# A change to a kernel

A Trainium2 kernel in raw Bass. Each change is traced through the code before it is run; then its result is given, and at the end why.

## The inputs

From the reference program:

~~~python
kernel_name = 'mk_seq_preln_d1_jaxref_r8_7ce3b1'
~~~

The reference program's inputs, by name, type and shape:

~~~text
L0_attn_x: float32 [4, 1024, 128]
L0_attn_Wqkv: float32 [128, 384]
L0_attn_Wout: float32 [128, 128]
L0_ffn_group_centroids: float32 [8, 128]
L0_ffn_expert_centroids: float32 [32, 128]
L0_ffn_bias: float32 [32]
L0_ffn_wg: float32 [32, 128, 256]
L0_ffn_wu: float32 [32, 128, 256]
L0_ffn_wd: float32 [32, 256, 128]
L0_ffn_sg: float32 [128, 256]
L0_ffn_su: float32 [128, 256]
L0_ffn_sd: float32 [256, 128]
~~~

## The kernel

This version passes the check below. Parts that the changes do not touch are left out, as marked.

~~~python
from collections import namedtuple
from contextlib import ExitStack
import concourse.bass as bass
from concourse import mybir
F32 = mybir.dt.float32
F32R = mybir.dt.float32r
BF16 = mybir.dt.bfloat16
U32 = mybir.dt.uint32
ALU = mybir.AluOpType
ACT = mybir.ActivationFunctionType
AX = mybir.AxisListType
P = 128
# ... lines 13 to 17 left out
Q_HI, Q_MID, Q_LO = slice(0, 7, 3), slice(1, 5, 3), slice(2, 3)
K_HI, K_MID, K_LO = slice(0, 3), slice(3, 5), slice(6, 7)
# ... lines 20 to 22 left out
NE, NGR, TOPG, TOPK = 32, 8, 4, 4
# ... lines 24 to 29 left out
def constants(N, T):
    import numpy as np
    cap = max(1, int(N / NE * TOPK * 1.25))
    p = np.arange(P)
    theta = (1.0 / np.float32(10000.0) ** (np.arange(HALF, dtype=np.float32) / np.float32(HALF))).astype(np.float32)
    pos = (np.arange(N) % T).astype(np.float32)
    freq = (pos[:, None] * theta[None, :]).astype(np.float32)
    per_tile = lambda a: a.reshape(N // P, P, HALF).transpose(1, 0, 2).reshape(P, -1)
    pen = np.zeros((P, N // P), np.float32)
    pen[PEN_ROW::STRIP, ::T // P] = NEG
    kb = np.arange(P)[None, :]
    qb = np.arange(WIN)[:, None]
    comb = np.zeros((P, P), np.float32)
    comb[:WIN] = np.where((kb > qb) & (kb <= qb + WIN), 0.0, NEG)
    head_rows = np.zeros((P, H), np.float32)
    for part in range(3):
        head_rows[WIN + part * H:WIN + (part + 1) * H] = np.eye(H)
    fields = {
        "cos": per_tile(np.cos(freq)),
        "sin": per_tile(np.sin(freq)),
        "pen": pen,
        "ident": np.eye(P),
        "before": (p[:, None] < p[None, :]),
        "maskq": np.where((kb > p[:, None] % WIN) & (kb <= p[:, None] % WIN + WIN), 0.0, NEG),
        "comb": comb,
# ... lines 55 to 61 stand in the diff
        where[name] = (at, a.shape[1])
        at += a.shape[1]
    return np.concatenate([np.asarray(a, np.float32) for a in fields.values()], 1), where, cap
def block_kernel(nc, x, w_qkv, w_out, group_c, expert_c, bias, w_g, w_u, w_d, s_g, s_u, s_d, const, out, where, cap):
    BT, T, D = x.shape
    N = BT * T
    NT = N // P
# ... lines 69 to 89 stand in the diff
        def sem(name):
            return ctx.enter_context(nc.semaphore(name))
# ... lines 92 to 98 stand in the diff
            return cst[:, at:at + n]
        cos = field("cos").rearrange("p (t i) -> p t i", i=HALF)
        sin = field("sin").rearrange("p (t i) -> p t i", i=HALF)
# ... lines 102 to 108 stand in the diff
        before_b = sb("before_b", [P, P], BF16)
        ones_b = sb("ones_b", [P, P], BF16)
        maskq_b = sb("maskq_b", [P, P], BF16)
        comb_st = sb("comb_st", [P, H, P], BF16)
        comb_mv = sb("comb_mv", [P, 2, P], BF16)
        cent = sb("cent", [NGR + NE, D])
        cent_sq = sb("cent_sq", [NGR + NE, D])
        cent_n = sb("cent_n", [NGR + NE, 4])
        centT = sb("centT", [P, NGR + NE])
        bias_b = sb("bias_b", [P, NE])
# ... lines 119 to 143 left out
        on = sb("on", [P, 2, D])
        oT = sb("oT", [P, 2, P])
        xfe = sb("xfe", [P, 2, TOPK, ROW])
# ... lines 147 to 157 left out
        ed4 = sb("ed4", [P, 2, TOPK])
        ex4 = sb("ex4", [P, 2, TOPK])
        exs = sb("exs", [P, 2, 1])
        exr = sb("exr", [P, 1])
        oh = sb("oh", [P, TOPK, NE])
        msel = sb("msel", [P, 2, NE], BF16)
        macc = sb("macc", [P, 2, NE], BF16)
        ohp = sb("ohp", [P, TOPK, NE])
        posk = sb("posk", [P, TOPK])
        keep = sb("keep", [P, TOPK])
        slotf = sb("slotf", [P, TOPK])
        slotf2 = sb("slotf2", [P, TOPK])
        sidx = sb("sidx", [P, 2, TOPK], U32)
        sgw = sb("sgw", [P, FF])
        suw = sb("suw", [P, FF])
        sdw = sb("sdw", [P, 2, D])
        wgu = sb("wgu", [P, 2, 2, FF])
        wdn = sb("wdn", [P, 2, 2, D])
        sact = sb("sact", [P, 2, 2, 512])
        fill = sb("fill", [P, ST, ROW])
        xg = sb("xg", [P, 2, ST, ROW])
        wgu_parts = sb("wgu_parts", [P, 2, 2, 2, FF], F32R)
# ... lines 180 to 189 stand in the diff
        v_prev split_hi split_rest split_mid split_lo qkT_done qT_evac kT_evac k_prev p1_scores p1_reduced negm mT_done mT_evac
# ... lines 191 to 204 stand in the diff
        def hold(eng):
            eng.nop(nofuse=True)
        def attention_steps(eng, step):
            FIRST = 6
            LAST = FIRST + (NT - 1 - FIRST) // 2 * 2
            def straight(tau):
                step(tau, *[tile_of((tau - k) // 2, (tau - k) % 2) if 0 <= tau - k < NT else None
                            for k in range(-1, 5)])
            for tau in range(-1, FIRST):
                straight(tau)
            with eng.Fori(0, (LAST - FIRST) // 2) as i:
# ... lines 216 to 218 left out
            for tau in range(LAST, NT + 4):
                straight(tau)
        def lagged_steps(eng, step, count, ahead):
# ... lines 222 to 228 left out
            with eng.Fori(0, (LAST - FIRST) // 2) as i:
# ... lines 230 to 239 left out
        def _(sp):
            sp.dma_start(cst[:, :], const).then_inc(S.const_loaded, 16)
            sp.dma_start(x_all[:, 0:4, :], x_v[:, 0:4, :]).then_inc(S.x_first, 16)
            sp.wait_ge(S.wqkv_loaded, 16)
            sp.dma_start(x_all[:, 4:NT, :], x_v[:, 4:NT, :]).then_inc(S.x_loaded, 16)
            sp.dma_start(sgw[:, :], s_g).then_inc(S.w_loaded, 16)
            sp.dma_start(suw[:, :], s_u).then_inc(S.w_loaded, 16)
            sp.dma_start(sdw[:, :, :], s_d.rearrange("(c p) n -> p c n", c=2)).then_inc(S.w_loaded, 16)
            def load_wgu(e, c):
                sp.dma_start(wgu[:, c, 0], w_g[e]).then_inc(wgu_arrived[c], 16)
                sp.dma_start(wgu[:, c, 1], w_u[e]).then_inc(wgu_arrived[c], 16)
            def load_wdn(e, c):
# ... lines 252 to 263 stand in the diff
            for b in range(2):
                sp.wait_ge(dispatched[b], 16 * TOPK * (NT // 2))
            for e in range(2):
                load_slots(e, e)
            def reload(e, c):
                sp.wait_ge(S.xgT_done, 2 * (e - 1))
                sp.wait_ge(S.ypair_ready, e - 1)
                load_slots(e, c)
                sp.wait_ge(S.wgu_lo, e - 1)
                load_wgu(e, c)
            def reload_down(e, c):
                sp.wait_ge(S.down_done, e - 1)
                load_wdn(e, c)
            reload(2, 0)
            with sp.Fori(0, (NE - 4) // 2) as i:
                for k in (3, 4):
                    reload(2 * i + k, k % 2)
                    reload_down(2 * i + (k - 1), (k - 1) % 2)
            reload(NE - 1, 1)
            reload_down(NE - 2, 0)
# ... lines 284 to 300 stand in the diff
            g.memset(mhalf[:, :], -0.5).then_inc(S.cent_len, 1)
            g.memset(qk[:, :, :, :, :, :], 0.0).then_inc(S.fills, 1)
            g.memset(v_cur[:, :, :, :], 0.0).then_inc(S.fills, 1)
            g.memset(v_mix[:, :, :, :], 0.0).then_inc(S.fills, 1)
            pool.wait_ge(S.fills, 3)
            g.memset(qk[:, :, 0, :, 7, 0:1], 1.0).then_inc(S.fills, 1)
# ... lines 307 to 314 stand in the diff
            pool.wait_ge(S.cent_len, 2)
            g.tensor_tensor(cent_n[:, 2:3], cent_n[:, 1:2], mhalf[0:NGR + NE, 0:1], ALU.pow).then_inc(S.cent_len, 1)
            def step(tau, tn, tf, tp, ts, tw, tr):
                if tf is not None:
                    b = tf.b
                    pool.wait_ge(S.rope_ab, 3 * tf.n + 3)
                    wait(pool, S.split_hi, 2 * (tf.n - 1))
                    wait(pool, S.split_rest, tf.n - 1)
                    g.tensor_tensor(rr[:, b], ra[:, :], rb[:, :], ALU.add).then_inc(S.rope_r, 1)
                if tr is not None:
                    pool.wait_ge(S.xfT_evac, tr.n + 1)
                    hold(pool)
                    g.tensor_copy(xfT_all[:, bass.ts(tr.n, P)], xfT[:, tr.b]).then_inc(S.xfT_kept, 1)
# ... lines 328 to 336 left out
                    g.tensor_tensor(pout[:, c, lo:hi], pin[:, c, lo:hi], mhalf[:, lo:hi], ALU.pow)\
                     .then_inc(S.pow_done, 1)
                if tf is not None:
                    pool.wait_ge(S.split_mid, 2 * tf.n + 2)
                    r = r1[:, :].rearrange("p (w h d) -> p w h d", w=2, h=H)
                    g.tensor_tensor(qk[:, tf.b, 0, :, 2, :], r[:, 0], qk[:, tf.b, 0, :, 4, :], ALU.subtract)\
                     .then_inc(S.split_lo, 1)
                    g.tensor_tensor(qk[:, tf.b, 1, :, 6, :], r[:, 1], qk[:, tf.b, 1, :, 4, :], ALU.subtract)\
                     .then_inc(S.split_lo, 1)
# ... lines 346 to 352 stand in the diff
                        pool.wait_ge(S.filled, 16 * NE)
                    pool.wait_ge(S.slot_ready, tr.n + 1)
# ... lines 355 to 360 stand in the diff
                            out=slots_d, out_offset=bass.IndirectOffsetOnAxis(ap=sidx[:, tr.b, k:k + 1], axis=0),
# ... lines 362 to 395 stand in the diff
            act.dma_start(cent[0:NGR, :], group_c).then_inc(S.cent_loaded, 16)
            act.dma_start(cent[NGR:NGR + NE, :], expert_c).then_inc(S.cent_loaded, 16)
            act.dma_start(wqkv[:, :], w_qkv).then_inc(S.wqkv_loaded, 16)
            act.dma_start(wout[:, :], w_out).then_inc(S.attn_w_loaded, 16)
            act.dma_start(bias_b[:, :], bias.rearrange("(o e) -> o e", o=1).broadcast_to([P, NE]))\
               .then_inc(S.attn_w_loaded, 16)
            act.wait_ge(S.cent_loaded, 32)
            a.activation(cent_sq[:, :], cent[:, :], ACT.Square, accum_out=cent_n[:, 0:1]).then_inc(S.cent_sum, 1)
            act.wait_ge(S.const_loaded, 16)
            a.copy(comb_st[0:WIN], field("comb")[0:WIN].unsqueeze(1).broadcast_to([WIN, H, P])).then_inc(S.comb_cast, 1)
            a.copy(comb_st[WIN:WIN + 3 * H], field("head_rows")[WIN:WIN + 3 * H].unsqueeze(2)
                   .broadcast_to([3 * H, H, P])).then_inc(S.comb_cast, 1)
            def step(tau, tn, tf, tp, ts, tw, tr):
                def high_parts(w):
                    if tf is not None:
# ... lines 411 to 415 left out
                        a.copy(qk[:, tf.b, w, :, (Q_HI, K_HI)[w], :],
                               rr[:, tf.b, w * D:(w + 1) * D].rearrange("p (h d) -> p h d", h=H)
                               .unsqueeze(2).broadcast_to([P, H, 3, DH])).then_inc(S.split_hi, 1)
                def exponentials(u):
                    if ts is not None:
                        wait(act, S.pv_done, ts.n - 1)
                        act.wait_ge(S.p2_scores, NU * ts.n + (u + 1))
                        a.activation(pt[:, ts.b, u], bank[2 + u % 2][:, :], ACT.Exp, scale=QK_SCALE)\
                         .then_inc(S.exp_done, 1)
                if tr is not None:
# ... lines 426 to 428 left out
                    a.copy(xfT[:, tr.b], bank[4][:, 3 * D:3 * D + P]).then_inc(S.xfT_evac, 1)
                if tf is not None:
                    act.wait_ge(S.xnT_done, tf.n + 1)
                    wait(act, S.qkv_done, tf.n - 1)
                    a.copy(xnT[:, tf.b], bank[3][:, 2 * P:3 * P]).then_inc(S.xnT_evac, 1)
                if tp is not None:
# ... lines 435 to 437 left out
                    a.copy(kT[:, tp.b, :, WIN:SPAN], bank[6][:, :].bitcast(BF16).rearrange("p (g t) -> p g t", g=NG))\
                     .then_inc(S.kT_evac, 1)
                if tr is not None:
                    act.wait_ge(S.xf_ready, tr.n + 1)
                    a.copy(xfe[:, tr.b, 1:TOPK, 0:D], xfe[:, tr.b, 0:1, 0:D].broadcast_to([P, TOPK - 1, D]))\
                     .then_inc(S.xf_copied, 1)
                if tw is not None:
                    act.wait_ge(S.oT_done, tw.n + 1)
                    wait(act, S.wout_done, tw.n - 1)
                    a.copy(oT[:, tw.b], bank[3][:, 0:P]).then_inc(S.oT_evac, 1)
# ... lines 448 to 451 left out
                if tr is not None:
                    act.wait_ge(S.route, 12 * tr.n + 10)
                    wait(act, S.gate_done, 2 * (tr.n - 1))
                    a.activation(ex4[:, tr.b], ed4[:, tr.b], ACT.Exp, accum_out=exs[:, tr.b]).then_inc(S.gate_exp, 1)
                exponentials(2)
                exponentials(3)
                if ts is not None:
                    act.wait_ge(S.pv_done, ts.n + 1)
                    wait(act, S.pvT_done, ts.n - 1)
                    a.copy(pvT[:, ts.b], bank[7][:, :]).then_inc(S.pv_evac, 1)
                if tf is not None:
# ... lines 463 to 467 left out
                    a.copy(v_cur[:, b, :, 0:DH], v).then_inc(S.v_evac, 1)
                    a.copy(v_mix[WIN:P, b, :, 0:DH], v[0:WIN]).then_inc(S.v_evac, 1)
                    if not isinstance(tf.n, int) or tf.n:
                        act.wait_ge(S.v_evac, 2 * tf.n)
                        a.copy(v_mix[0:WIN, b, :, 0:DH], v_cur[WIN:P, 1 - b, :, 0:DH]).then_inc(S.v_prev, 1)
                if tp is not None:
                    act.wait_ge(S.mT_done, tp.n + 1)
                    wait(act, S.p2_scores, NU * (tp.n - 1))
                    a.copy(comb_mv[WIN:WIN + 3 * H, tp.b, :], bank[1][:, :].bitcast(BF16)[0:3 * H, 0:P])\
                     .then_inc(S.mT_evac, 1)
                if tf is not None:
                    wait(act, S.p2_scores, NU * (tf.n - 1))
                    act.wait_ge(S.qkT_done, 2 * tf.n + 1)
                    a.copy(qT[:, tf.b], bank[5][:, :].bitcast(BF16).rearrange("p (g t) -> p g t", g=NG))\
# ... lines 482 to 489 left out
            shared_steps(shared_step, 0, SHARED_EARLY)
            def expert_step(en, e, ed):
                def silu(ch):
                    for h in range(2):
                        act.wait_ge(S.gu_done, 8 * e.n + (4 * ch + 2 * h + 1))
                        a.activation(hact[:, e.b, h, ch * CH:(ch + 1) * CH], bank[2 + h][:, 0:CH], ACT.Silu)\
                         .then_inc(S.h_act, 1)
                if en is not None:
                    act.wait_ge(wgu_arrived[en.b], 32 * (en.half + 1))
                    wait(act, S.gu_done, 8 * (en.n - 1))
                    a.copy(wgu_parts[:, en.b, 0], wgu[:, en.b]).then_inc(S.wgu_hi, 1)
                if e is not None:
                    wait(act, S.down_done, e.n - 1)
                    silu(0)
# ... lines 504 to 521 stand in the diff
            pe.wait_ge(S.casts, 7)
            pe.wait_ge(S.wqkv_loaded, 16)
            pe.wait_ge(S.attn_w_loaded, 16 * 2)
            def step(tau, tn, tf, tp, ts, tw, tr):
                def first_scores(u):
                    s, g4 = u % NS, u // NS * 4
                    bk = bank[u % 2]
                    wait(pe, S.p1_reduced, NU * tp.n + (u - 1) if not isinstance(tp.n, int) or tp.n else u - 1)
                    if u == 1:
                        wait(pe, S.mT_evac, tp.n)
                    mm(bk[:, :].rearrange("p (c j) -> p c j", c=4), ident_b[:, :],
                       maskq_b[:, :].unsqueeze(1).broadcast_to([P, 4, P]), start=True, stop=False,
                       skip_group_check=True)
                    rows = slice(STRIP * s, STRIP * (s + 1))
# ... lines 536 to 542 left out
                def second_scores(u):
# ... lines 544 to 549 left out
                    rows = slice(STRIP * s, STRIP * (s + 1))
# ... lines 551 to 578 left out
                if tr is not None:
                    pe.wait_ge(S.xf_ready, tr.n + 1)
                    pe.wait_ge(S.v_evac, min(2 * (tr.n + 4), 2 * NT) if isinstance(tr.n, int) else 2 * (tr.n + 4))
                    nc.tensor.transpose(bank[4][:, 3 * D:3 * D + P], xfe[:, tr.b, 0, 0:D], ident[:, :])\
# ... lines 583 to 590 left out
                if tr is not None:
                    pe.wait_ge(S.xfT_evac, tr.n + 1)
                    pe.wait_ge(S.pv_evac, min(tr.n + 2, NT) if isinstance(tr.n, int) else tr.n + 2)
# ... lines 594 to 647 left out
                if tr is not None:
                    pe.wait_ge(S.sel_ready, tr.n + 1)
                    wait(pe, S.acc_ready, tr.n)
                    pe.wait_ge(S.kT_evac, min(tr.n + 4, NT) if isinstance(tr.n, int) else tr.n + 4)
# ... lines 652 to 661 left out
                if tp is not None:
                    pe.wait_ge(S.p1_reduced, NU * tp.n + NU)
                    pe.wait_ge(S.negm, 4 * tp.n + 4)
                    hold(pe)
# ... lines 666 to 679 left out
            pe.wait_ge(S.mT_evac, NT)
            pe.wait_ge(S.v_evac, 2 * NT)
            pe.wait_ge(S.pos_read, NT)
            pe.wait_ge(S.xfT_kept, NT)
            pe.wait_ge(S.x1_ready, NT)
            def shared_step(m, md):
                if m is not None:
                    for h in range(2):
                        cols = slice(h * P, (h + 1) * P)
                        wait(pe, S.sh_act, 2 * m.n + (h - 1) if not isinstance(m.n, int) or m.n else 0)
                        mm(bank[h][:, :], sgw[:, cols], xfT_all[:, bass.ts(m.n, 512)], start=True, stop=True)\
                          .then_inc(S.sh_gu, 1)
                        wait(pe, S.sh_mul, 2 * m.n + (h - 1) if not isinstance(m.n, int) or m.n else 0)
                        mm(bank[2 + h][:, :], suw[:, cols], xfT_all[:, bass.ts(m.n, 512)], start=True, stop=True)\
                          .then_inc(S.sh_gu, 1)
                if md is not None:
                    pe.wait_ge(S.sh_mul, 2 * md.n + 2)
                    wait(pe, S.sh_added, md.n - 1)
                    for j in range(4):
                        for h in range(2):
                            last = mm(bank[4 + md.b][:, j * D:(j + 1) * D], sact[:, md.b, h, j * P:(j + 1) * P],
                                      sdw[:, h, :], start=(h == 0), stop=(h == 1))
                    last.then_inc(S.sh_down, 1)
            shared_steps(shared_step, 0, SHARED_EARLY)
            pe.wait_ge(S.sh_added, SHARED_EARLY)
            def expert_step(en, e, ed):
                def gate_up(ch):
                    for h in range(2):
                        for w in range(2):
                            wait(pe, (S.h_act, S.h_mul)[w],
                                 4 * e.n + (2 * ch + h - 1) if not isinstance(e.n, int) or e.n else 2 * ch + h - 1)
                            for wp, xp in ((0, 0), (0, 1), (1, 0)):
                                last = mm(bank[2 + 2 * w + h][:, 0:CH],
                                          wgu_parts[:, e.b, wp, w, h * P:(h + 1) * P],
                                          xgT_parts[:, e.b, xp, ch * CH:(ch + 1) * CH],
                                          start=(wp + xp == 0), stop=(wp == 1))
                            last.then_inc(S.gu_done, 1)
                if en is not None:
                    pe.wait_ge(xg_arrived[en.b], 16 * (en.half + 1))
                    wait(pe, S.xgT_lo, 2 * en.n)
                    for j in range(ST):
                        tt = nc.tensor.transpose(bank[j // 4][:, j % 4 * P:(j % 4 + 1) * P], xg[:, en.b, j, 0:D],
                                                 ident[:, :])
                        if j == 3 or j == ST - 1:
                            tt.then_inc(S.xgT_done, 1)
                if e is not None:
                    pe.wait_ge(S.wgu_hi, e.n + 1)
                    pe.wait_ge(S.wgu_lo, e.n + 1)
                    pe.wait_ge(S.xgT_lo, 2 * e.n + 2)
                    gate_up(0)
# ... lines 730 to 736 stand in the diff
                                      hact[:, ed.b, h, j * P:(j + 1) * P], wdn[:, ed.b, h, :],
                                      start=(h == 0), stop=(h == 1))
                    last.then_inc(S.down_done, 1)
                if e is not None:
                    gate_up(1)
            lagged_steps(pe, expert_step, NE, True)
            pe.wait_ge(S.h_act, 4 * NE)
            pe.wait_ge(S.h_mul, 4 * NE)
            shared_steps(shared_step, SHARED_EARLY, N // 512)
        @block.vector
        def _(dve):
# ... lines 748 to 750 left out
            dve.wait_ge(S.const_loaded, 16)
            casts = [
                v.tensor_copy(ident_b[:, :], ident),
                v.tensor_copy(before_b[:, :], field("before")),
                v.tensor_copy(maskq_b[:, :], field("maskq")),
                v.tensor_copy(comb_mv[0:WIN], field("eye2")[0:WIN].unsqueeze(1).broadcast_to([WIN, 2, P])),
                v.tensor_copy(kT[:, 0, :, 0:WIN], pen[:, 0:1].unsqueeze(2).broadcast_to([P, NG, WIN])),
# ... lines 758 to 761 left out
            def step(tau, tn, tf, tp, ts, tw, tr):
# ... lines 763 to 770 left out
                row = lambda t: x_all[:, bass.ds(t.n, 1), :].rearrange("p o d -> p (o d)")
# ... lines 772 to 776 left out
                def over_sums():
                    dve.wait_ge(S.recip, tw.n + 1)
                    wait(dve, S.oT_done, tw.n - 1)
                    v.tensor_tensor(on[:, tw.b].rearrange("p (h d) -> p h d", h=H), pv[:, :, 0:DH],
                                    rec[:, :].unsqueeze(2).broadcast_to([P, H, DH]), ALU.mult).then_inc(S.onorm, 1)
                def add_attention():
                    dve.wait_ge(S.wout_done, tw.n + 1)
                    v.tensor_tensor(row(tw), row(tw), bank[3][:, P:2 * P], ALU.add).then_inc(S.x1_ready, 1)
                def second_stats():
                    dve.wait_ge(S.x1_ready, tw.n + 1)
                    hold(dve)
                    v.bn_stats(st2[:, :], row(tw)).then_inc(S.ln2, 1)
                def second_mean():
                    dve.wait_ge(S.ln2, 6 * tw.n + 1)
                    hold(dve)
                    v.bn_aggr(mv2[:, tw.b], st2[:, :]).then_inc(S.ln2, 1)
                def second_var():
                    dve.wait_ge(S.ln2, 6 * tw.n + 2)
                    v.tensor_scalar(pin[:, tw.b, 1:2], mv2[:, tw.b, 1:2], EPS, None, ALU.add).then_inc(S.ln2, 1)
# ... lines 796 to 798 left out
                def length_b():
                    dve.wait_ge(S.ln2, 6 * tw.n + 4)
                    v.tensor_scalar(ve[:, 1:2], ve[:, 0:1], mv2[:, tw.b, 1:2], float(D), ALU.mult, ALU.mult)\
# ... lines 802 to 805 left out
                def second_norm():
                    dve.wait_ge(S.pow_done, tau + 2)
                    wait(dve, dispatched[tw.b], 16 * TOPK * tw.half)
                    wait(dve, S.xfT_done, tw.n - 1)
                    v.tensor_scalar(xfe[:, tw.b, 0, 0:D], row(tw),
                                    mv2[:, tw.b, 0:1], pout[:, tw.b, 1:2], ALU.subtract, ALU.mult)\
# ... lines 812 to 816 left out
                def first_mean():
                    dve.wait_ge(S.ln1, 3 * tn.n + 1)
                    hold(dve)
                    v.bn_aggr(mv1[:, tn.b], st1[:, :]).then_inc(S.ln1, 1)
                def first_var():
                    dve.wait_ge(S.ln1, 3 * tn.n + 2)
                    v.tensor_scalar(pin[:, tn.b, 0:1], mv1[:, tn.b, 1:2], EPS, None, ALU.add).then_inc(S.ln1, 1)
                def first_norm():
                    dve.wait_ge(S.pow_done, tau + 2)
                    wait(dve, S.xnT_done, tn.n - 1)
                    v.tensor_scalar(xn[:, tn.b], row(tn), mv1[:, tn.b, 0:1], pout[:, tn.b, 0:1], ALU.subtract,
                                    ALU.mult).then_inc(S.xn_ready, 1)
                def rotate(part):
                    z = bank[4][:, 0:2 * D].rearrange("p (h c i) -> p h c i", c=2, i=HALF)
                    zb = rb[:, :].rearrange("p (h c i) -> p h c i", c=2, i=HALF)
                    ct = cos[:, bass.ds(tf.n, 1), :].broadcast_to([P, 4 * H, HALF])
                    stn = sin[:, bass.ds(tf.n, 1), :].broadcast_to([P, 2 * H, HALF])
                    if part == 0:
                        dve.wait_ge(S.qkv_done, tf.n + 1)
                        wait(dve, S.rope_r, tf.n)
                        v.tensor_tensor(ra[:, :].rearrange("p (m i) -> p m i", i=HALF),
                                        bank[4][:, 0:2 * D].rearrange("p (m i) -> p m i", i=HALF), ct,
                                        ALU.mult).then_inc(S.rope_ab, 1)
                    elif part == 1:
                        v.scalar_tensor_tensor(zb[:, :, 0], z[:, :, 1], -1.0, stn, ALU.mult, ALU.mult)\
                         .then_inc(S.rope_ab, 1)
                    else:
                        v.tensor_tensor(zb[:, :, 1], z[:, :, 0], stn, ALU.mult).then_inc(S.rope_ab, 1)
# ... lines 845 to 851 left out
                def middle(w):
                    dve.wait_ge(S.split_rest, tf.n + 1)
                    src = r1[:, w * D:(w + 1) * D].rearrange("p (h d) -> p h d", h=H)
                    v.tensor_copy(qk[:, tf.b, w, :, (Q_MID, K_MID)[w], :],
                                  src.unsqueeze(2).broadcast_to([P, H, 2, DH])).then_inc(S.split_mid, 1)
                def earlier_keys():
                    if not isinstance(tp.n, int) or tp.n:
                        dve.wait_ge(S.kT_evac, tp.n)
                        wait(dve, S.p2_scores, NU * (tp.n - 1))
                        v.tensor_scalar(kT[:, tp.b, :, 0:WIN], kT[:, 1 - tp.b, :, P:SPAN],
                                        pen[:, bass.ds(tp.n, 1)], None, ALU.add).then_inc(S.k_prev, 1)
# ... lines 863 to 868 left out
                def minus_hi():
                    dve.wait_ge(S.p1_reduced, NU * tp.n + NU)
                    wait(dve, S.mT_done, tp.n - 1)
                    v.tensor_scalar(mp[:, tp.b, 0], mx[:, tp.b], -1.0, None, ALU.mult).then_inc(S.negm, 1)
                def minus_rest():
                    dve.wait_ge(S.negm, 4 * tp.n + 1)
                    v.scalar_tensor_tensor(nm[:, :], mx[:, tp.b], -1.0, mp[:, tp.b, 0], ALU.mult,
# ... lines 876 to 882 left out
                def scores():
                    dve.wait_ge(S.router_done, tr.n + 1)
                    v.tensor_scalar(sc[:, :], bank[7][:, 0:NGR + NE], pout[:, tr.b, 2:3], None, ALU.mult)\
                     .then_inc(S.sc_ready, 1)
                def groups_a():
# ... lines 888 to 890 left out
                    v.tensor_tensor(es[:, :], sc[:, NGR:NGR + NE], bias_b[:, :], ALU.add).then_inc(S.route, 1)
                    v.max(gm8[:, :], sc[:, 0:NGR]).then_inc(S.route, 1)
                def groups_b():
                    dve.wait_ge(S.route, R * tr.n + 2)
                    hold(dve)
                    v.max_index(gi8[:, :], gm8[:, :], sc[:, 0:NGR]).then_inc(S.route, 1)
                def groups_c():
                    dve.wait_ge(S.route, R * tr.n + 3)
                    v.tensor_tensor(geq[:, :, :], numbers[:, 0:NGR].unsqueeze(2).broadcast_to([P, NGR, TOPG]),
                                    gi8[:, 0:TOPG].unsqueeze(1).broadcast_to([P, NGR, TOPG]), ALU.is_equal)\
                     .then_inc(S.route, 1)
                def groups_d():
                    dve.wait_ge(S.route, R * tr.n + 4)
                    v.tensor_reduce(gsel[:, :], geq[:, :, :], AX.X, ALU.add).then_inc(S.route, 1)
                def masked_a():
                    dve.wait_ge(S.route, R * tr.n + 5)
                    v.tensor_scalar(gpen[:, :], gsel[:, :], 1e9, -1e9, ALU.mult, ALU.add).then_inc(S.route, 1)
                    v.tensor_tensor(by_group(es2[:, :]), by_group(es[:, :]),
                                    gsel[:, :].unsqueeze(2).broadcast_to([P, NGR, EPG]), ALU.mult)\
                     .then_inc(S.route, 1)
                def masked_b():
                    dve.wait_ge(S.route, R * tr.n + 7)
                    v.tensor_tensor(by_group(es[:, :]), by_group(es2[:, :]),
                                    gpen[:, :].unsqueeze(2).broadcast_to([P, NGR, EPG]), ALU.add)\
                     .then_inc(S.route, 1)
                def experts_a():
                    dve.wait_ge(S.route, R * tr.n + 8)
                    hold(dve)
                    v.max(em8[:, :], es[:, :]).then_inc(S.route, 1)
                def experts_b():
                    dve.wait_ge(S.route, R * tr.n + 9)
                    wait(dve, S.gate_exp, tr.n - 1)
                    hold(dve)
                    v.tensor_scalar(ed4[:, tr.b], em8[:, 0:TOPK], em8[:, 0:1], None, ALU.subtract)\
                     .then_inc(S.route, 1)
                    v.max_index(ei8[:, :], em8[:, :], es[:, :]).then_inc(S.route, 1)
                def marks_a():
                    dve.wait_ge(S.route, R * tr.n + 11)
                    v.tensor_tensor(oh[:, :, :], numbers.unsqueeze(1).broadcast_to([P, TOPK, NE]),
                                    ei8[:, 0:TOPK].unsqueeze(2).broadcast_to([P, TOPK, NE]), ALU.is_equal)\
                     .then_inc(S.route, 1)
                def marks_b():
                    dve.wait_ge(S.route, R * tr.n + 12)
                    wait(dve, S.pos_done, tr.n - 1)
                    with nc.allow_low_precision("marks are 0 or 1"):
                        v.tensor_reduce(msel[:, tr.b], oh[:, :, :].rearrange("p k e -> p e k"), AX.X, ALU.add)\
                         .then_inc(S.sel_ready, 1)
                def totals():
                    dve.wait_ge(S.pos_done, tr.n + 1)
                    v.tensor_tensor(macc[:, 1 - tr.b], macc[:, tr.b], msel[:, tr.b], ALU.add).then_inc(S.acc_ready, 1)
                def positions_a():
                    dve.wait_ge(S.pos_done, tr.n + 1)
                    v.tensor_tensor(ohp[:, :, :], oh[:, :, :],
                                    bank[6][:, P:P + NE].unsqueeze(1).broadcast_to([P, TOPK, NE]), ALU.mult)\
                     .then_inc(S.pos_read, 1)
                def positions_b():
                    dve.wait_ge(S.pos_read, tr.n + 1)
                    v.tensor_reduce(posk[:, :], ohp[:, :, :], AX.X, ALU.add).then_inc(S.slots, 1)
                def slots_a():
                    dve.wait_ge(S.slots, 4 * tr.n + 1)
                    v.tensor_scalar(keep[:, :], posk[:, :], float(cap), None, ALU.is_lt).then_inc(S.slots, 1)
                    v.scalar_tensor_tensor(slotf[:, :], ei8[:, 0:TOPK], float(cap), posk[:, :], ALU.mult,
                                           ALU.add).then_inc(S.slots, 1)
                def slots_b():
                    dve.wait_ge(S.slots, 4 * tr.n + 3)
                    v.scalar_tensor_tensor(slotf2[:, :], keep[:, :], -OOB, slotf[:, :], ALU.mult, ALU.add)\
                     .then_inc(S.slots, 1)
                def slots_c():
                    dve.wait_ge(S.slots, 4 * tr.n + 4)
                    wait(dve, dispatched[tr.b], 16 * TOPK * tr.half)
                    v.tensor_scalar(sidx[:, tr.b], slotf2[:, :], OOB, None, ALU.add).then_inc(S.slot_ready, 1)
                def gates_a():
                    dve.wait_ge(S.gate_exp, tr.n + 1)
# ... lines 964 to 971 stand in the diff
                at(tw, weight_sums)
                at(tn, first_stats)
                at(tw, over_sums)
                at(tp, earlier_keys)
                at(tn, first_mean)
                at(tr, scores)
                at(tr, groups_a)
                at(tn, first_var)
                at(tr, groups_b)
# ... lines 981 to 1019 left out
                if isinstance(tau, int) and tau == 0:
                    dve.wait_ge(S.cent_len, 3)
                    v.tensor_scalar(cent_sq[:, :], cent[:, :], cent_n[:, 2:3], None, ALU.mult).then_inc(S.cent_unit, 1)
# ... lines 1023 to 1025 left out
            def shared_step(m, md):
                if m is not None:
                    for h in range(2):
                        dve.wait_ge(S.sh_act, 2 * m.n + (h + 1))
                        dve.wait_ge(S.sh_gu, 4 * m.n + (2 * h + 2))
                        v.tensor_tensor(sact[:, m.b, h], sact[:, m.b, h], bank[2 + h][:, :], ALU.mult)\
                         .then_inc(S.sh_mul, 1)
                if md is not None:
                    dve.wait_ge(S.sh_down, md.n + 1)
                    xs = x_all[:, bass.ds(4 * md.n, 4), :]
# ... lines 1036 to 1056 stand in the diff
                        dve.wait_ge(S.h_act, 4 * e.n + (2 * ch + h + 1))
                        dve.wait_ge(S.gu_done, 8 * e.n + (4 * ch + 2 * h + 2))
                        hs = hact[:, e.b, h, ch * CH:(ch + 1) * CH]
                        v.tensor_tensor(hs, hs, bank[4 + h][:, 0:CH], ALU.mult).then_inc(S.h_mul, 1)
# ... lines 1061 to 1071 stand in the diff
                    for q, (bk, at, to) in enumerate(halves):
                        dve.wait_ge(S.xgT_done, 2 * en.n + (q + 1))
                        v.tensor_copy(hi[:, at:to], bk[:, 0:to - at]).then_inc(S.xgT_hi, 1)
                    for q, (bk, at, to) in enumerate(halves):
                        dve.wait_ge(S.xgT_hi, 2 * en.n + (q + 1))
                        v.tensor_tensor(lo[:, at:to], bk[:, 0:to - at], hi[:, at:to].bitcast(F32), ALU.subtract)\
                         .then_inc(S.xgT_lo, 1)
                if e is not None:
                    times_up(0)
                if en is not None:
                    dve.wait_ge(S.wgu_hi, en.n + 1)
                    v.tensor_tensor(wgu_parts[:, en.b, 1], wgu[:, en.b], wgu_parts[:, en.b, 0].bitcast(F32),
# ... lines 1084 to 1104 stand in the diff
    import numpy as _np
    import concourse.bacc as _bacc
    from concourse import mybir as _mybir
    from concourse.bass_utils import run_bass_kernel_spmd as _run
    nc = _bacc.Bacc("TRN2", target_bir_lowering=False, num_devices=1)
    arrays, args = {}, []
    for name in _INS:
        a = _np.ascontiguousarray(inputs[name])
        arrays[f"in_{name}_dram"] = a
        args.append(nc.dram_tensor(f"in_{name}_dram", a.shape, _mybir.dt.from_np(a.dtype), kind="ExternalInput").ap())
    shape = inputs["L0_attn_x"].shape
    const, where, cap = constants(shape[0] * shape[1], shape[1])
    arrays["constants_dram"] = const
    args.append(nc.dram_tensor("constants_dram", const.shape, _mybir.dt.float32, kind="ExternalInput").ap())
    args.append(nc.dram_tensor("out_0_dram", shape, _mybir.dt.float32, kind="ExternalOutput").ap())
    block_kernel(nc, *args, where, cap)
    r = _run(nc, [arrays], core_ids=[0])
    return r.results[0]["out_0_dram"]
~~~

## The check

Each version is built for the chip and then run in the instruction-level simulator with its race detector on. The run must end, and the outputs must be finite and agree with the reference within bounds. A version can fail by a data race, a semaphore race, a deadlock, NaN or inf, wrong values, a read of memory that it has not written, or a refusal by the build. The simulator fills memory that was never written with NaN and refuses most reads of bytes that still belong to an earlier tile.

## Change 1, to the kernel above

~~~diff
--- before.py
+++ after.py
@@ -55,7 +55,8 @@
         "head_rows": head_rows,
         "eye2": np.concatenate([np.eye(P)[:, :WIN], np.eye(P)[:, :WIN]], 1),
         "numbers": np.tile(np.arange(NE), (P, 1)),
-        "pair": ((np.arange(N // P)[None, :, None] * P + p[:, None, None]) * TOPK + np.arange(TOPK)).reshape(P, -1),
+        "token": p[:, None] * (N // P) + np.arange(N // P)[None, :],
+        "spare": N + np.arange(cap // P)[None, :] * P + p[:, None],
     }
     at, where = 0, {}
     for name, a in fields.items():
@@ -69,21 +70,21 @@
     NSLOT = NE * cap
     ST = cap // P
     SPAN = P + WIN
-    ROW = D + 1
+    ROW = D + 2
     OOB = float(1 << 20)
     QK_SCALE = float(DH) ** -0.5
     CH = cap // 2
     SHARED_EARLY = 2
-    NR = 8
-    CSTEPS = 5
-    COMB_EARLY = 4 * (N // 512 - SHARED_EARLY - 2)
+    NACC, NCH = 2, 4
+    TCH = NT // NCH
+    ZEROS = NACC * (NCH + 1)
     assert D == P and cap % P == 0 and NT % 2 == 0 and H * DH == D
     x_v = x.rearrange("b (t p) d -> p (b t) d", p=P)
     out_v = out.rearrange("b (t p) d -> p (b t) d", p=P)
     slots_d = nc.dram_tensor("expert_slots", [NSLOT, ROW], F32, kind="Internal").ap()
-    pairs_d = nc.dram_tensor("pair_results", [N * TOPK, D], F32, kind="Internal").ap()
+    sums_d = [nc.dram_tensor(f"token_sums{a}", [N + cap, D], F32, kind="Internal").ap() for a in range(NACC)]
     slots_v = slots_d.rearrange("(e p j) c -> e p (j c)", p=P, j=ST)
-    pairs_v = pairs_d.rearrange("(t p k) d -> t p (k d)", p=P, k=TOPK)
+    sums_v = [d[0:N, :].rearrange("(p q t) d -> p q (t d)", p=P, q=NCH) for d in sums_d]
     with ExitStack() as ctx:
         def sb(name, shape, dt=F32):
             return ctx.enter_context(nc.sbuf_tensor(name, shape, dt))
@@ -92,7 +93,6 @@
         bank = [ctx.enter_context(nc.psum_tensor(f"bank{i}", [P, 512], F32)) for i in range(8)]
         x_all = sb("x_all", [P, NT, D])
         xfT_all = sb("xfT_all", [P, N])
-        gates = sb("gates", [P, NT, TOPK])
         cst = sb("cst", [P, const.shape[1]])
         def field(name):
             at, n = where[name]
@@ -102,7 +102,8 @@
         pen = field("pen")
         ident = field("ident")
         numbers = field("numbers")
-        pair = field("pair").rearrange("p (t k) -> p t k", k=TOPK)
+        token = field("token")
+        spare = field("spare")
         wqkv = sb("wqkv", [P, 3 * D])
         wout = sb("wout", [P, D])
         ident_b = sb("ident_b", [P, P], BF16)
@@ -180,10 +181,9 @@
         xgT_parts = sb("xgT_parts", [P, 2, 2, cap], F32R)
         hact = sb("hact", [P, 2, 2, cap])
         yout = sb("yout", [P, 2, ST, D])
-        ypair = sb("ypair", [P, 2, ST])
+        ypair = sb("ypair", [P, 2, ST, 2])
         yidx = sb("yidx", [P, 2, ST], U32)
-        rload = sb("rload", [P, NR, TOPK, D])
-        gates_late = sb("gates_late", [P, NR, 2])
+        sums = sb("sums", [P, NCH, NACC, TCH, D])
         names = """const_loaded x_first x_loaded wqkv_loaded attn_w_loaded w_loaded cent_loaded fill_done zero_done filled zeroed
         cent_sum cent_len cent_unit centT_done centT_evac casts comb_cast fills
         ln1 ln2 pow_done xn_ready xnT_done xnT_evac qkv_done rope_ab rope_r v_evac
@@ -191,14 +191,14 @@
         p2_scores exp_done pv_done pv_evac pvT_done recip onorm oT_done oT_evac wout_done x1_ready xf_ready xf_copied xfe_id
         xfT_done xfT_evac xfT_kept router_done sc_ready route gate_exp gate_done sel_ready acc_ready pos_done
         pos_read slots slot_ready sh_gu sh_act sh_mul sh_down sh_added
-        xgT_done xgT_hi xgT_lo wgu_hi wgu_lo gu_done h_act h_mul down_done y_evac ypair_ready yidx_ready late_gates late_gated late_sum comb_step stored""".split()
+        xgT_done xgT_hi xgT_lo wgu_hi wgu_lo gu_done h_act h_mul down_done y_evac ypair_ready yidx_ready comb_step stored""".split()
         S = namedtuple("Semaphores", names)(*[sem(n) for n in names])
         dispatched = [sem(f"dispatched{b}") for b in range(2)]
         wgu_arrived = [sem(f"wgu_arrived{b}") for b in range(2)]
         wdn_arrived = [sem(f"wdn_arrived{b}") for b in range(2)]
         xg_arrived = [sem(f"xg_arrived{b}") for b in range(2)]
         y_sent = [sem(f"y_sent{b}") for b in range(2)]
-        r_arrived = [sem(f"r_arrived{b}") for b in range(NR // 2)]
+        r_arrived = [sem(f"r_arrived{q}") for q in range(NCH)]
         def wait(eng, s, value):
             if not (isinstance(value, int) and value < 1):
                 eng.wait_ge(s, value)
@@ -252,12 +252,15 @@
                 sp.dma_start(wdn[:, c], w_d[e].rearrange("(h p) n -> p h n", p=P)).then_inc(wdn_arrived[c], 16)
             def load_slots(e, c):
                 sp.dma_start(xg[:, c].rearrange("p j c -> p (j c)"), slots_v[e]).then_inc(xg_arrived[c], 16)
-            sp.wait_ge(S.fill_done, 2)
+            sp.wait_ge(S.fill_done, 3)
             with sp.Fori(0, NE) as e:
                 sp.dma_start(slots_v[e], fill[:, :, :].rearrange("p j c -> p (j c)")).then_inc(S.filled, 16)
             sp.wait_ge(S.zero_done, 1)
-            with sp.Fori(0, NT) as t:
-                sp.dma_start(pairs_v[t], rload[:, 0].rearrange("p k d -> p (k d)")).then_inc(S.zeroed, 16)
+            for a in range(NACC):
+                for q in range(NCH):
+                    sp.dma_start(sums_v[a][:, q, :], sums[:, 0, 0].rearrange("p t d -> p (t d)")).then_inc(S.zeroed, 16)
+                sp.dma_start(sums_d[a][N:N + cap, :].rearrange("(j p) d -> p j d", p=P), sums[:, 0, 0, 0:ST, :])\
+                  .then_inc(S.zeroed, 16)
             for e in range(2):
                 load_wgu(e, e)
                 load_wdn(e, e)
@@ -284,17 +287,11 @@
             reload_down(NE - 1, 1)
             for b in range(2):
                 sp.wait_ge(y_sent[b], 16 * ST * (NE // 2))
-            sp.wait_ge(S.zeroed, 16 * NT)
-            pairs_in = pairs_d.rearrange("(t p k) d -> p t (k d)", p=P, k=TOPK)
-            def load_results(q, c):
-                sp.dma_start(rload[:, 2 * c:2 * c + 2].rearrange("p t k d -> p t (k d)"),
-                             pairs_in[:, bass.ds(2 * q, 2), :]).then_inc(r_arrived[c], 16)
-            for c in range(NR // 2):
-                load_results(c, c)
-            with sp.Fori(0, NT // NR - 1) as i:
-                for c in range(NR // 2):
-                    sp.wait_ge(S.comb_step, CSTEPS * ((NR // 2) * i + (c + 1)))
-                    load_results((NR // 2) * i + (NR // 2 + c), c)
+            sp.wait_ge(S.zeroed, 16 * ZEROS)
+            for q in range(NCH):
+                for a in range(NACC):
+                    sp.dma_start(sums[:, q, a].rearrange("p t d -> p (t d)"), sums_v[a][:, q, :])\
+                      .then_inc(r_arrived[q], 16)
         @block.gpsimd
         def _(pool):
             g = nc.gpsimd
@@ -307,8 +304,10 @@
             g.memset(v_cur[:, :, :, DH:DH + 1], 1.0).then_inc(S.fills, 1)
             g.memset(v_mix[:, :, :, DH:DH + 1], 1.0).then_inc(S.fills, 1)
             g.memset(fill[:, :, 0:D], 0.0).then_inc(S.fill_done, 1)
-            g.memset(fill[:, :, D:ROW], OOB).then_inc(S.fill_done, 1)
-            g.memset(rload[:, 0], 0.0).then_inc(S.zero_done, 1)
+            g.memset(fill[:, :, D + 1:ROW], 0.0).then_inc(S.fill_done, 1)
+            g.memset(sums[:, 0, 0], 0.0).then_inc(S.zero_done, 1)
+            pool.wait_ge(S.const_loaded, 16)
+            g.tensor_copy(fill[:, :, D:D + 1], spare.unsqueeze(2)).then_inc(S.fill_done, 1)
             pool.wait_ge(S.cent_sum, 1)
             pool.wait_ge(S.cent_len, 1)
             g.tensor_scalar(cent_n[:, 1:2], cent_n[:, 0:1], 1e-24, None, ALU.max).then_inc(S.cent_len, 1)
@@ -346,7 +345,8 @@
                 if tw is not None:
                     wait(pool, dispatched[tw.b], 16 * TOPK * tw.half)
                     hold(pool)
-                    g.tensor_copy(xfe[:, tw.b, :, D:ROW], pair[:, bass.ds(tw.n, 1), :].rearrange("p o k -> p k o"))\
+                    g.tensor_copy(xfe[:, tw.b, :, D:D + 1],
+                                  token[:, bass.ds(tw.n, 1)].unsqueeze(1).broadcast_to([P, TOPK, 1]))\
                      .then_inc(S.xfe_id, 1)
                 if tr is not None:
                     if isinstance(tr.n, int) and tr.n == 0:
@@ -355,6 +355,7 @@
                     pool.wait_ge(S.xfe_id, tr.n + 1)
                     pool.wait_ge(S.xf_ready, tr.n + 1)
                     pool.wait_ge(S.xf_copied, tr.n + 1)
+                    pool.wait_ge(S.gate_done, 2 * tr.n + 2)
                     hold(pool)
                     for k in range(TOPK):
                         g.indirect_dma_start(
@@ -362,34 +363,18 @@
                             in_=xfe[:, tr.b, k, :], in_offset=None, bounds_check=NSLOT - 1,
                             oob_is_err=False).then_inc(dispatched[tr.b], 16)
             attention_steps(pool, step)
-            pool.wait_ge(S.zeroed, 16 * NT)
+            pool.wait_ge(S.zeroed, 16 * ZEROS)
             with pool.Fori(0, NE // 2) as i:
                 for c in range(2):
                     e = 2 * i + c
                     pool.wait_ge(S.yidx_ready, e + 1)
-                    pool.wait_ge(S.y_evac, 2 * e + 2)
-                    hold(pool)
                     for j in range(ST):
+                        pool.wait_ge(S.y_evac, ST * e + (j + 1))
+                        hold(pool)
                         g.indirect_dma_start(
-                            out=pairs_d, out_offset=bass.IndirectOffsetOnAxis(ap=yidx[:, c, j:j + 1], axis=0),
-                            in_=yout[:, c, j, :], in_offset=None, bounds_check=N * TOPK - 1,
-                            oob_is_err=False).then_inc(y_sent[c], 16)
-            pool.wait_ge(S.gate_done, 2 * NT)
-            with pool.Fori(0, NT // NR) as i:
-                for c in range(NR // 2):
-                    q = (NR // 2) * i + c
-                    tiles = slice(2 * c, 2 * c + 2)
-                    g.tensor_copy(gates_late[:, tiles, :], gates[:, bass.ds(2 * q, 2), 2:TOPK])\
-                     .then_inc(S.late_gates, 1)
-                    pool.wait_ge(r_arrived[c], 16 * (i + 1))
-                    pool.wait_ge(S.late_gates, q + 1)
-                    hold(pool)
-                    g.tensor_tensor(rload[:, tiles, 2:TOPK, :], rload[:, tiles, 2:TOPK, :],
-                                    gates_late[:, tiles, :].unsqueeze(3).broadcast_to([P, 2, 2, D]), ALU.mult)\
-                     .then_inc(S.late_gated, 1)
-                    pool.wait_ge(S.late_gated, q + 1)
-                    g.tensor_tensor(rload[:, tiles, 2, :], rload[:, tiles, 2, :], rload[:, tiles, 3, :], ALU.add)\
-                     .then_inc(S.late_sum, 1)
+                            out=sums_d[c], out_offset=bass.IndirectOffsetOnAxis(ap=yidx[:, c, j:j + 1], axis=0),
+                            in_=yout[:, c, j, :], in_offset=None, bounds_check=N + cap - 1,
+                            oob_is_err=True, compute_op=ALU.add).then_inc(y_sent[c], 16)
         @block.scalar
         def _(act):
             a = nc.scalar
@@ -504,18 +489,20 @@
                 if ed is not None:
                     act.wait_ge(S.down_done, ed.n + 1)
                     wait(act, y_sent[ed.b], 16 * ST * ed.half)
-                    a.copy(yout[:, ed.b, 0:4], bank[6][:, :].rearrange("p (j d) -> p j d", d=D))\
-                     .then_inc(S.y_evac, 1)
-                    a.copy(yout[:, ed.b, 4:ST], bank[7][:, 0:D].rearrange("p (j d) -> p j d", d=D))\
-                     .then_inc(S.y_evac, 1)
+                    act.wait_ge(S.ypair_ready, ed.n + 1)
+                    hold(act)
+                    for j in range(ST):
+                        a.activation(yout[:, ed.b, j], bank[6 + j // 4][:, j % 4 * D:(j % 4 + 1) * D], ACT.Copy,
+                                     scale=ypair[:, ed.b, j, 1:2]).then_inc(S.y_evac, 1)
                 if e is not None:
                     silu(1)
             lagged_steps(act, expert_step, NE, True)
             shared_steps(shared_step, SHARED_EARLY, N // 512)
-            with act.Fori(0, NT // 2) as i:
-                act.wait_ge(S.comb_step, CSTEPS * (i + 1))
-                act.dma_start(out_v[:, bass.ds(2 * i, 2), :], x_all[:, bass.ds(2 * i, 2), :]).then_inc(S.stored, 16)
-            act.wait_ge(S.stored, 16 * NT // 2)
+            for q in range(NCH):
+                act.wait_ge(S.comb_step, 2 * q + 2)
+                act.dma_start(out_v[:, TCH * q:TCH * (q + 1), :], x_all[:, TCH * q:TCH * (q + 1), :])\
+                   .then_inc(S.stored, 16)
+            act.wait_ge(S.stored, 16 * NCH)
         @block.tensor
         def _(pe):
             mm = nc.tensor.matmul
@@ -730,7 +717,7 @@
                 if ed is not None:
                     pe.wait_ge(wdn_arrived[ed.b], 16 * (ed.half + 1))
                     pe.wait_ge(S.h_mul, 4 * ed.n + 4)
-                    wait(pe, S.y_evac, 2 * ed.n)
+                    wait(pe, S.y_evac, ST * ed.n)
                     for j in range(ST):
                         for h in range(2):
                             last = mm(bank[6 + j // 4][:, j % 4 * D:(j % 4 + 1) * D],
@@ -964,8 +951,8 @@
                     v.reciprocal(exr[:, :], exs[:, tr.b]).then_inc(S.gate_done, 1)
                 def gates_b():
                     dve.wait_ge(S.gate_done, 2 * tr.n + 1)
-                    v.scalar_tensor_tensor(gates[:, bass.ds(tr.n, 1), :].rearrange("p o k -> p (o k)"), ex4[:, tr.b],
-                                           exr[:, :], keep[:, :], ALU.mult, ALU.mult).then_inc(S.gate_done, 1)
+                    v.tensor_scalar(xfe[:, tr.b, :, D + 1], ex4[:, tr.b], exr[:, :], None, ALU.mult)\
+                     .then_inc(S.gate_done, 1)
                 def at(tile, operation, *args):
                     if tile is not None:
                         operation(*args)
@@ -1036,21 +1023,14 @@
                     v.tensor_tensor(xs, xs, bank[4 + md.b][:, :].rearrange("p (t d) -> p t d", d=D), ALU.add)\
                      .then_inc(S.sh_added, 1)
             shared_steps(shared_step, 0, SHARED_EARLY)
-            def combine(q, c, turn):
-                dve.wait_ge(r_arrived[c], 16 * (turn + 1))
-                for k in range(2):
-                    for h in range(2):
-                        t = 2 * q + h
-                        xt = x_all[:, bass.ds(t, 1), :].rearrange("p o d -> p (o d)")
-                        if k:
-                            dve.wait_ge(S.comb_step, CSTEPS * q + (h + 1))
-                        gk = gates[:, bass.ds(t, 1), k:k + 1].rearrange("p o k -> p (o k)")
-                        v.scalar_tensor_tensor(xt, rload[:, 2 * c + h, k], gk, xt, ALU.mult, ALU.add)\
-                         .then_inc(S.comb_step, 1)
-                dve.wait_ge(S.comb_step, CSTEPS * q + 4)
-                dve.wait_ge(S.late_sum, q + 1)
-                xp = x_all[:, bass.ds(2 * q, 2), :]
-                v.tensor_tensor(xp, xp, rload[:, 2 * c:2 * c + 2, 2], ALU.add).then_inc(S.comb_step, 1)
+            def combine(q):
+                dve.wait_ge(r_arrived[q], 16 * NACC)
+                dve.wait_ge(S.sh_added, 2 * q + 2)
+                xs = x_all[:, TCH * q:TCH * (q + 1), :]
+                for a in range(NACC):
+                    if a:
+                        dve.wait_ge(S.comb_step, NACC * q + a)
+                    v.tensor_tensor(xs, xs, sums[:, q, a], ALU.add).then_inc(S.comb_step, 1)
             def expert_step(en, e, ed):
                 def times_up(ch):
                     for h in range(2):
@@ -1061,11 +1041,9 @@
                 if ed is not None:
                     dve.wait_ge(S.ypair_ready, ed.n + 1)
                     wait(dve, y_sent[ed.b], 16 * ST * ed.half)
-                    v.tensor_copy(yidx[:, ed.b], ypair[:, ed.b]).then_inc(S.yidx_ready, 1)
+                    v.tensor_copy(yidx[:, ed.b], ypair[:, ed.b, :, 0]).then_inc(S.yidx_ready, 1)
                 if en is not None:
                     dve.wait_ge(xg_arrived[en.b], 16 * (en.half + 1))
-                    wait(dve, S.yidx_ready, en.n - 1)
-                    v.tensor_copy(ypair[:, en.b], xg[:, en.b, :, D]).then_inc(S.ypair_ready, 1)
                     wait(dve, S.gu_done, 8 * (en.n - 1))
                     hi, lo = xgT_parts[:, en.b, 0], xgT_parts[:, en.b, 1]
                     halves = ((bank[0], 0, 4 * P), (bank[1], 4 * P, cap))
@@ -1084,21 +1062,17 @@
                                     ALU.subtract).then_inc(S.wgu_lo, 1)
                 if e is not None:
                     times_up(1)
+                if en is not None:
+                    wait(dve, S.yidx_ready, en.n - 1)
+                    wait(dve, S.y_evac, ST * (en.n - 1))
+                    v.tensor_copy(ypair[:, en.b], xg[:, en.b, :, D:ROW]).then_inc(S.ypair_ready, 1)
             lagged_steps(dve, expert_step, NE, True)
             def shared_and_combine(m, md):
                 shared_step(m, md)
-                if md is not None and md.n > SHARED_EARLY and md.n < N // 512 - 1:
-                    q = 2 * (md.n - SHARED_EARLY - 1)
-                    dve.wait_ge(S.sh_added, md.n)
-                    combine(q, q % (NR // 2), q // (NR // 2))
-                    combine(q + 1, (q + 1) % (NR // 2), (q + 1) // (NR // 2))
+                if md is not None and md.n % 2:
+                    combine(md.n // 2)
+            combine(0)
             shared_steps(shared_and_combine, SHARED_EARLY, N // 512)
-            dve.wait_ge(S.sh_added, N // 512)
-            for q in range(COMB_EARLY // 2, NR):
-                combine(q, q % (NR // 2), q // (NR // 2))
-            with dve.Fori(0, NT // NR - 2) as i:
-                for c in range(NR // 2):
-                    combine((NR // 2) * i + (NR + c), c, i + 2)
 _INS = ["L0_attn_x", "L0_attn_Wqkv", "L0_attn_Wout", "L0_ffn_group_centroids", "L0_ffn_expert_centroids",
         "L0_ffn_bias", "L0_ffn_wg", "L0_ffn_wu", "L0_ffn_wd", "L0_ffn_sg", "L0_ffn_su", "L0_ffn_sd"]
 def kernel(**inputs):
~~~

### Trace

1. Hunks in order.
- Constants: `pair` becomes `token` and `spare`.
- Shapes: ROW is D + 2; NACC, NCH, TCH and ZEROS are new; `pairs_d` becomes two `sums_d`.
- SBUF: `gates`, `rload` and `gates_late` go; `sums` is new; `ypair` gains a last dimension of 2.
- Semaphores: the `late_*` names go; `r_arrived` has one entry per q.
- SP: `fill_done` wait is 3; zeroing and result loads are rewritten.
- Pool: `fill` columns, `xfe` column D, a `gate_done` wait before dispatch, accumulating scatter; the late-gate loop goes.
- ACT: evacuation of banks 6 and 7 becomes ST scaled copies; stores go in four pieces.
- PE: the `y_evac` count is ST per expert.
- DVE: `gates_b` writes `xfe[..., D + 1]`; new `combine`; the `ypair` copy moves to the end of the step.

2. Sizes. The old evacuation `yout[:, ed.b, 4:ST]` from `bank[7][:, 0:D]` gives ST = 5, so cap = 640, N = 4096, NT = 32, TCH = 8, ZEROS = 10. `N // 512` is 8. `spare` is `[P, 5]`, `token` is `[P, 32]`; both fit the concatenation. `sums` is 4*2*8*128*4 = 32768 B per partition. `rload` freed 16384 B, `gates` 512, `gates_late` 64, and `cst` shrinks by 91 words; growth is near 15.6 KiB. The full total cannot be formed, since many allocations are left out. The printed large buffers come to roughly 140 KiB against about 208 KiB, so no shortage is shown.

3. Row numbering. `token` holds p*32 + t. `sums_v` splits rows as "(p q t)" with q = 4, t = 8, so row p*32 + 8q + t' lands at partition p, tile 8q + t'. `x_v` puts that tile at `x_all[:, 8q + t']`. For p = 3, t = 17 the row is 113, read at q = 2, t' = 1, tile 17. The mapping agrees.

4. Fill. Columns 0:D, D + 1 and D are each written by one Pool instruction that increments `fill_done`; SP waits for 3, so all three finished. The copy from `spare` follows `pool.wait_ge(S.const_loaded, 16)`, whose DMA is the first on SP, so no cycle with SP's later wait. Slot (e, p, j) gets N + 128j + p, between 4096 and 4735, inside `bounds_check=N + cap - 1`. Gate 0 and data 0 make a finite, zero result in spare rows.

5. Zeroing. `sums[:, 0, 0]` is `[P, 8, 128]`, memset before `zero_done`. Each a makes four chunk DMAs and one for spare rows using `0:ST`, 5 of 8 tiles. Total 10 DMAs, 160 increments. Pool waits `16 * ZEROS` = 160 before the first scatter and SP waits it before overwriting `sums[:, 0, 0]`. Both the DRAM writes and the SBUF reads are closed by that full count.

6. Gate column. Does `xfe[:, tr.b, :, D + 1]` get overwritten while the DMAs of tile n - 2 read it? `second_norm` on the same DVE queue already waited `dispatched[tw.b]` for `16 * TOPK * tw.half` when this tile was tw, one step before or earlier. For n = 2 that is 64, all four DMAs of tile 0; n = 31 needs 960, fifteen tiles. The write is ordered. Reading side: `gates_b` makes `gate_done` 2n + 2 and Pool waits exactly that. Output `[P, 4]` with step 130, input `ex4` `[P, 4]`, scalar `exr` `[P, 1]`: legal for VectorE. ACT and Pool write columns 0:D and D only.

7. Can the added Pool wait close a cycle? The wait is on the step's dispatch, the last thing in the printed Pool step. DVE waits `pow_done` at tau + 2, which Pool raises earlier in step tau; `split_lo` and `xfe_id` are earlier too. `gate_exp` depends on `route` and `gate_done` two tiles back, not on this dispatch. Part of DVE's call order is left out, but no printed DVE wait asks for a Pool result later than this dispatch in the same step.

8. Dropping `keep` from the gate: a dropped pair has `slotf2 + OOB` beyond NSLOT - 1 and `oob_is_err=False`, so it is not dispatched. A kept pair has factor 1. Values agree.

9. Expert steps, with en = k, e = k - 1, ed = k - 2, as the waits imply; the body of `lagged_steps` is left out. DVE writes `ypair[k % 2]` at the end, after `yidx_ready` k - 1 and `y_evac` 5(k - 1). Those mean expert k - 2's index copy and all its scaled copies are done. For k = 0 and 1 the waits are skipped, nothing having been read. Middle trip k = 10: `yidx_ready` 9, `y_evac` 45, experts 0 to 8 read. Last k = 31: 30 and 150.

10. Deadlock there? ACT's order is silu(0) of k - 1, evacuation of k - 2, silu(1) of k - 1. DVE's `times_up(1)` of k - 1 needs that silu(1), so by the time DVE reaches `ypair`, `y_evac` is already issued. ACT's evacuation needs `ypair_ready` k - 1, set at the end of DVE step k - 2. SP's `reload(e, c)` needs `ypair_ready` e - 1, end of DVE step e - 2, which needs only slots of e - 2 and earlier. No loop appears. The same wait protects `xg` from reload before column D:ROW is copied.

11. ACT operands. Bank is `6 + j // 4`: j = 0..3 bank 6, j = 4 bank 7 columns 0:128, matching PE's writes. The scale is `[P, 1]` fp32, which the Trainium skill's ScalarE page allows as a per-partition pointer; Copy with such a scale is ordinary multiplication. PE's `ST * ed.n` wait covers every copy of the expert before, so banks 6 and 7 are not shared in time.

12. Do accumulating scatters collide? Indices within one expert are distinct tokens or distinct spare rows, so its five DMAs touch disjoint rows; no index repeats in one DMA. Adjacent experts use different accumulators. Experts e and e + 2 share both tokens and spare rows. The Trainium skill's DMA page says an accumulate must wait for an earlier one's semaphore. DVE's `yidx` copy for e + 2 waits `y_sent[c]` at `16 * ST * half`; for e = 2 that is 80, all five scatters of expert 0. Pool waits `yidx_ready` e + 1 = 3. For e = 31, 15 halves, 1200. Completion, not issue, orders them. Accumulation issued from GpSimd, as the DMA page requires, in fp32.

13. Per-j Pool waits: `ST * e + (j + 1)`, with ACT incrementing once per j; at e = 31, j = 4 it is 160, the total. `yout` reuse waits `y_sent`. The index exists through `yidx_ready`.

14. Loads and combine. SP waits both `y_sent` at 16*5*16 = 1280, then two DMAs per q raise `r_arrived[q]` to 32 = `16 * NACC`. `combine(0)` needs `sh_added` 2, produced early. It stalls DVE until scatters finish, but those need nothing that DVE issues after it. Then md = 3, 5, 7 give q = 1, 2, 3, needing 4, 6, 8. The old code indexed a list by a number worked out from `md.n`, so `md.n` is a Python int. `comb_step` runs 2q + 1, 2q + 2; the second add waits the first, and ACT waits 2q + 2 before storing eight tiles. `stored` reaches 64.

15. Weighing. Removed late-gate waits served only removed buffers. The riskiest access is the read-modify-write by experts of equal parity on one accumulator, closed by `wait(dve, y_sent[ed.b], 16 * ST * ed.half)` ahead of `yidx_ready`. What remains open is the space total, left-out step order, and builder acceptance of the accumulating scatter. The forecast is a pass.

Verdict before the run: it passes the check (chance of passing: 80 in 100).

### Result

The version passed the check. It also gave the right result on a Trainium2 chip.

## Why change 1 passed

A near version failed with a data race:

~~~text
RaceCondition: Single-core race (core 0)
READ(token_sums0) without proper synchronization with prior op WRITE(token_sums0) that updates y_sent0 to 16, but this READ only waited on y_sent0 >= 0. Both are SDMA packets (numbered per (queue, engine) ring, over the whole run, in the order their producers registered them): prior is packet #128 on SWDGE queue 0 (qPoolDynamic) engine 2; current is packet #129 on SWDGE queue 0 (qPoolDynamic) engine 2: same ring (engine 2), but no packet from #128 up to (not including) #129 carries DMB, and a bit on the later packet itself orders nothing before it. Remedy: DMB on the earlier packet (or one bet [cut]
[cut]
~~~

From that version to this one:

~~~diff
--- before.py
+++ after.py
@@ -57,5 +57,5 @@
         "numbers": np.tile(np.arange(NE), (P, 1)),
         "token": p[:, None] * (N // P) + np.arange(N // P)[None, :],
-        "spare": N + p[:, None],
+        "spare": N + np.arange(cap // P)[None, :] * P + p[:, None],
     }
     at, where = 0, {}
@@ -83,5 +83,5 @@
     out_v = out.rearrange("b (t p) d -> p (b t) d", p=P)
     slots_d = nc.dram_tensor("expert_slots", [NSLOT, ROW], F32, kind="Internal").ap()
-    sums_d = [nc.dram_tensor(f"token_sums{a}", [N + P, D], F32, kind="Internal").ap() for a in range(NACC)]
+    sums_d = [nc.dram_tensor(f"token_sums{a}", [N + cap, D], F32, kind="Internal").ap() for a in range(NACC)]
     slots_v = slots_d.rearrange("(e p j) c -> e p (j c)", p=P, j=ST)
     sums_v = [d[0:N, :].rearrange("(p q t) d -> p q (t d)", p=P, q=NCH) for d in sums_d]
@@ -260,5 +260,6 @@
                 for q in range(NCH):
                     sp.dma_start(sums_v[a][:, q, :], sums[:, 0, 0].rearrange("p t d -> p (t d)")).then_inc(S.zeroed, 16)
-                sp.dma_start(sums_d[a][N:N + P, :], sums[:, 0, 0, 0, :]).then_inc(S.zeroed, 16)
+                sp.dma_start(sums_d[a][N:N + cap, :].rearrange("(j p) d -> p j d", p=P), sums[:, 0, 0, 0:ST, :])\
+                  .then_inc(S.zeroed, 16)
             for e in range(2):
                 load_wgu(e, e)
@@ -307,5 +308,5 @@
             g.memset(sums[:, 0, 0], 0.0).then_inc(S.zero_done, 1)
             pool.wait_ge(S.const_loaded, 16)
-            g.tensor_copy(fill[:, :, D:D + 1], spare.unsqueeze(1).broadcast_to([P, ST, 1])).then_inc(S.fill_done, 1)
+            g.tensor_copy(fill[:, :, D:D + 1], spare.unsqueeze(2)).then_inc(S.fill_done, 1)
             pool.wait_ge(S.cent_sum, 1)
             pool.wait_ge(S.cent_len, 1)
@@ -373,5 +374,5 @@
                         g.indirect_dma_start(
                             out=sums_d[c], out_offset=bass.IndirectOffsetOnAxis(ap=yidx[:, c, j:j + 1], axis=0),
-                            in_=yout[:, c, j, :], in_offset=None, bounds_check=N + P - 1,
+                            in_=yout[:, c, j, :], in_offset=None, bounds_check=N + cap - 1,
                             oob_is_err=True, compute_op=ALU.add).then_inc(y_sent[c], 16)
         @block.scalar
~~~

The place most likely to break is the accumulating scatter. For one expert, Pool issues five DMAs (j = 0 to 4) into one `sums_d[c]`. Between them it waits only on `y_evac`, never on `y_sent`. The Trainium skill's DMA page states the rule: an accumulate reads its destination and writes it later, so another access to those bytes must wait for its semaphore. With no such wait inside an expert, the rows must be disjoint.

Real tokens occur at most once per expert. Unfilled slots stay apart through `N + np.arange(cap // P)[None, :] * P + p[:, None]`, copied by `g.tensor_copy(fill[:, :, D:D + 1], spare.unsqueeze(2))`. Slot (p, j) gets row 4096 + 128j + p.

The near version had `N + p[:, None]` broadcast over ST, so empty slots (p, 0) to (p, 4) all named one row. Its message shows a read of `token_sums0` that had waited only for `y_sent0 >= 0`, after a write raising it to 16, in adjacent packets on one ring. That is likely j = 0 and j = 1 of expert 0; the printed part of the message names no instruction.

Experts e and e + 2 share rows but are ordered by `wait(dve, y_sent[ed.b], 16 * ST * ed.half)` before `yidx_ready`.

The trace in hindsight. Step 12 decided it: "distinct tokens or distinct spare rows, so its five DMAs touch disjoint rows", resting on step 4's 128j + p.

Step 2 is false in "growth is near 15.6 KiB". The changes are +32768 for `sums`, -16384, -512, -64 and -364 for `cst`, and +132 for `xfe`, `fill`, `xg` and `ypair`. That makes 15576 bytes, about 15.2 KiB. Nothing rested on it.

Steps 9 and 10 rest on the left-out body of `lagged_steps`, and step 7 on a partly left-out DVE order. The pass settles the three doubts of step 15 for this build: space, step order and builder acceptance of the accumulating scatter. The separate chip run gave the right result too.

To carry over. When scatters become accumulating, list every row that DMAs in flight together can name, padding slots included, and check that each pair is either disjoint or separated by a completion wait.
